# A change to a kernel

A Trainium2 kernel in Tile. Each change is traced through the code before it is run; then its result is given, and at the end why.

## The inputs

From the reference program:

~~~python
kernel_name = 'mk_flamingo_gated_d4_seqx_r8_2cd954'
~~~

The reference program's inputs, by name, type and shape:

~~~text
x: float32 [32, 64, 256]
ctx_2048: float32 [32, 64, 256]
mask_BxS2_bk0: bool [32, 64]
g_xattn: float32 [4]
g_ffn: float32 [4]
L0_ffn_gate_w: float32 [8, 256]
L0_ffn_w1: float32 [8, 256, 176]
L0_ffn_w3: float32 [8, 256, 176]
L0_ffn_w2: float32 [8, 176, 256]
L0_ffn_sw1: float32 [256, 352]
L0_ffn_sw3: float32 [256, 352]
L0_ffn_sw2: float32 [352, 256]
L1_xattn_Wq: float32 [256, 256]
L1_xattn_Wg: float32 [256, 256]
L1_xattn_bg: float32 [256]
L1_xattn_Wkv: float32 [512, 256]
L1_xattn_Wo: float32 [256, 256]
L1_ffn_router_w: float32 [8, 256]
L1_ffn_gate_w: float32 [8, 512, 256]
L1_ffn_up_w: float32 [8, 512, 256]
L1_ffn_down_w: float32 [8, 256, 512]
L2_xattn_Wq: float32 [256, 256]
L2_xattn_Wk: float32 [64, 256]
L2_xattn_Wv: float32 [64, 256]
L2_xattn_Wfc: float32 [256, 256]
L2_xattn_bfc: float32 [256]
L2_ffn_W1: float32 [7, 256, 256]
L2_ffn_Wg: float32 [7, 256, 256]
L2_ffn_W2: float32 [7, 256, 256]
L2_ffn_Ws1: float32 [256, 256]
L2_ffn_Wsg: float32 [256, 256]
L2_ffn_Ws2: float32 [256, 256]
L2_ffn_gate_w: float32 [256, 7]
L2_ffn_gate_b: float32 [7]
L2_ffn_biases: float32 [7]
L3_xattn_decay: float32 []
L3_xattn_W_in: float32 [256, 256]
L3_xattn_b_in: float32 [256]
L3_xattn_W_out: float32 [256, 256]
L3_xattn_b_out: float32 [256]
L3_xattn_gamma: float32 [256]
L3_xattn_beta: float32 [256]
L3_ffn_w1: float32 [1024, 256]
L3_ffn_w2: float32 [256, 1024]
~~~

## The kernel

This version passes the check below. Parts that the changes do not touch are left out, as marked.

~~~python
import math
from contextlib import ExitStack, contextmanager
import concourse.bass as bass
import concourse.tile as tile
from concourse import mybir
from concourse.masks import make_identity
F32 = mybir.dt.float32
F32R = mybir.dt.float32r
F16 = mybir.dt.float16
BF16 = mybir.dt.bfloat16
I32 = mybir.dt.int32
I8 = mybir.dt.int8
# ... lines 13 to 15 left out
AX = mybir.AxisListType
PSUM = bass.MemoryType.PSUM
DRAM = bass.MemoryType.DRAM
P = 128
D = 256
NT = 16
TOK = NT * P
G = 4
GT = NT // G
BIG = 1.0e30
LN_EPS = 1e-5
class K:
    def __init__(self, tc, ctx, a, out, upto=8, only=None):
# ... lines 29 to 31 left out
        self.const = e(tc.tile_pool(name="const", bufs=1))
        self.wk = e(tc.tile_pool(name="wk", bufs=2))
        self.sm = e(tc.tile_pool(name="sm", bufs=4))
        self.ps = e(tc.tile_pool(name="ps", bufs=2, space=PSUM))
        self.dr = e(tc.tile_pool(name="dr", bufs=1, space=DRAM))
    def pool(self, name, bufs=2, side=None):
        return self.tc.tile_pool(name=name, bufs=bufs, reuse_waits="tile", **({"side": side} if side else {}))
# ... lines 39 to 68 left out
    def load_split(self, pool, name, src, parts, cols, eng_hi="act", eng_lo="dve", step=512, dma=None):
# ... lines 70 to 72 left out
        for c0 in range(0, cols, step):
            n = min(step, cols - c0)
            st = self.wk.tile([P, step], F32, name="wstage", tag="wstage", bufs=2)
# ... lines 76 to 78 left out
    def setup(self):
        nc, a, const = self.nc, self.a, self.const
        self.X = const.tile([P, NT, D], F32, name="X")
# ... lines 82 to 91 left out
        self.tg = const.tile([P, 8], F32, name="tg")
# ... lines 93 to 150 left out
    def ln_group(self, g, dst, eng="pool"):
        nc = self.nc
        st = self.sm.tile([P, GT, 6], F32, name="st", tag="st")
# ... lines 154 to 170 left out
        return self.wk.tile([P, GT, D], F32, name="xn", tag="xn", bufs=2)
    def transpose_group(self, pl, xn, split=True, bufs=2):
# ... lines 173 to 187 left out
    def l0x(self):
        nc, a, tc = self.nc, self.a, self.tc
        with self.pool("l0x") as pl:
# ... lines 191 to 207 left out
            nc.vector.tensor_scalar(valg, val, self.tg[:, 0:1], None, ALU.mult)
            for g in range(G):
                xn = self.xn_tile()
                self.ln_group(g, xn)
                th, tl = self.transpose_group(pl, xn)
# ... lines 213 to 222 left out
                for i in range(GT):
                    t = g * GT + i
                    c = slice(i * P, (i + 1) * P)
# ... lines 226 to 230 left out
                    nc.vector.tensor_reduce(mx, s, AX.X, ALU.max)
# ... lines 232 to 235 left out
                    nc.scalar.activation(pr, s, AF.Exp, bias=nm, scale=1.0 / 16.0, accum_out=sm)
# ... lines 237 to 247 left out
                    nc.vector.scalar_tensor_tensor(self.X[:, t, :], o, rsg, self.X[:, t, :], ALU.mult, ALU.add)
    def route(self, keep, sel, E, KK, NB, all_be=False):
        with self.pool("rt", 2, "right") as pl:
            return self.route_in(keep, pl, sel, E, KK, NB, all_be)
    def route_in(self, keep, pl, sel, E, KK, NB, all_be):
        nc, V = self.nc, self.nc.vector
# ... lines 254 to 258 left out
        def bc(x):
            return x.unsqueeze(1).to_broadcast([P, E, NT])
        rev = self.revidx[:, 0:E, :]
        oh = []
        cur = sel
        for k in range(KK):
            m = keep.tile([P, NT], F32, name=f"m{k}", bufs=1)
            V.tensor_reduce(m, over_e(cur), AX.X, ALU.max)
            eq = t3("eq")
            V.tensor_tensor(eq, cur, bc(m), ALU.is_equal)
# ... lines 269 to 271 left out
            V.tensor_reduce(m2, over_e(pr), AX.X, ALU.max)
            o = keep.tile([P, E, NT], F32, name=f"oh{k}", bufs=1)
            V.tensor_tensor(o, pr, bc(m2), ALU.is_equal)
            oh.append((o, m))
            if k < KK - 1:
# ... lines 277 to 279 left out
        ohs = t3("ohs", BF16)
        if KK == 2:
            V.tensor_tensor(ohs, oh[0][0], oh[1][0], ALU.add)
        else:
            o2 = t3("ohs2")
            V.tensor_tensor(o2, oh[0][0], oh[1][0], ALU.add)
            V.tensor_tensor(ohs, o2, oh[2][0], ALU.add)
        rp = self.p_f([P, 2, P])
        flat = ohs.rearrange("p e t -> p (e t)")
# ... lines 289 to 301 left out
        W = (NB + 7) // 8
        R = P if all_be else 1
        eb1 = eb[0:R, 0 : E - 1].unsqueeze(1).to_broadcast([R, W * 8, E - 1])
        ib = self.iota[0:R, 0 : W * 8].unsqueeze(2).to_broadcast([R, W * 8, E - 1])
        ge = pl.tile([R, W * 8, E - 1], F32, name="ge", bufs=1)
        V.tensor_tensor(ge, ib, eb1, ALU.is_ge)
        be = keep.tile([R, W * 8], F32, name="be", bufs=1)
        V.tensor_reduce(be, ge, AX.X, ALU.add)
        bs = pl.tile([1, W, 8], F32, name="bs", bufs=1)
        V.tensor_tensor(
            bs, be[0:1].rearrange("o (w i) -> o w i", i=8), self.pow8.unsqueeze(1).to_broadcast([1, W, 8]), ALU.mult
        )
        wd = pl.tile([1, W], F32, name="wd", bufs=1)
        V.tensor_reduce(wd, bs, AX.X, ALU.add)
        words = keep.tile([1, W], I32, name="words", bufs=1)
        V.tensor_copy(words, wd)
        s1 = t3("s1")
        V.tensor_tensor(fl(s1), fl(inc), rp[:, 1, 0:N], ALU.subtract)
        s2 = t3("s2")
        V.tensor_tensor(fl(s2), fl(s1), rp[:, 0, 0:N], ALU.add)
        s3 = t3("s3")
        bb = base.unsqueeze(2).to_broadcast([P, E, NT])
        V.scalar_tensor_tensor(s3, bb, 128.0, s2, ALU.mult, ALU.add)
        slot = pl.tile([P, KK, NT], F32, name="slot", bufs=1)
        for k in range(KK):
            q = t3(f"q{k}")
            V.tensor_tensor(q, oh[k][0], s3, ALU.mult)
            V.tensor_reduce(slot[:, k, :], over_e(q), AX.X, ALU.add)
        hii = pl.tile([P, KK, NT], I32, name="hii", bufs=1)
        V.tensor_scalar(hii, slot, 1.0 / 128.0, -0.498, ALU.mult, ALU.add)
        hif = pl.tile([P, KK, NT], F32, name="hif", bufs=1)
        V.tensor_copy(hif, hii)
        lof = pl.tile([P, KK, NT], F32, name="lof", bufs=1)
        V.scalar_tensor_tensor(lof, hif, -128.0, slot, ALU.mult, ALU.add)
        pm = self.p_f([P, 2, NB])
        for k in range(KK):
            B = pl.tile([P, NT, 2, NB], F16, name="permB", bufs=2)
            e = B[:, :, 1, :]
            V.tensor_tensor(
                e, self.iota[:, 0:NB].unsqueeze(1).to_broadcast([P, NT, NB]), hif[:, k, :].unsqueeze(2).to_broadcast([P, NT, NB]), ALU.is_equal
            )
            nc.gpsimd.tensor_tensor(B[:, :, 0, :], e, self.tokid1.unsqueeze(2).to_broadcast([P, NT, NB]), ALU.mult)
            if k != 1:
                nc.gpsimd.tensor_scalar(e, e, float(k), 0.0, ALU.mult, ALU.add)
            for t in range(0, NT, 4):
                A = pl.tile([P, 4, P], F16, name="permA", bufs=3)
                V.tensor_tensor(
                    A, self.iota.unsqueeze(1).to_broadcast([P, 4, P]), lof[:, k, t : t + 4].unsqueeze(2).to_broadcast([P, 4, P]), ALU.is_equal
                )
                for i in range(4):
                    nc.tensor.matmul(
                        pm, A[:, i, :], B[:, t + i], start=k == 0 and t + i == 0, stop=k == KK - 1 and t + i == NT - 1
                    )
        pc = pl.tile([P, 2, NB], F32, name="pc", bufs=1)
        V.tensor_copy(pc, pm)
        idx = keep.tile([P, NB], I32, name="idx", bufs=1)
        V.tensor_scalar(idx, pc[:, 0, :], -1.0, 0.0, ALU.add, ALU.max)
        r1 = pl.tile([P, NB], F32, name="r1", bufs=1)
        V.scalar_tensor_tensor(r1, pc[:, 1, :], float(TOK), pc[:, 0, :], ALU.mult, ALU.add)
        r2 = pl.tile([P, NB], F32, name="r2", bufs=1)
# ... lines 362 to 368 stand in the diff
    def put(self, yd, dst, b, ys):
        i = self.nc.gpsimd.indirect_dma_start(yd[:, :], bass.IndirectOffsetOnAxis(ap=dst[:, b : b + 1], axis=0), ys, None)
        i = getattr(i, "ins", i)
        key = f"rows{self._no}"
# ... lines 373 to 388 stand in the diff
        return v[-1] if isinstance(v, tuple) else v
    def block_expert(self, vals, b, strides, emax):
        pe = self.nc.tensor
        g, i = b // 8, b % 8
        r = pe.alloc_register(name=f"be{self.uid()}")
# ... lines 394 to 396 left out
        for s in strides:
            q = pe.alloc_register(name=f"bs{self.uid()}")
# ... lines 399 to 401 left out
    def uid(self):
        self._u = getattr(self, "_u", 0) + 1
        return self._u
    def l0_weights(self, wp):
        nc, a = self.nc, self.a
        sh, sl = self.load_split(wp, "sw", a["l0_sw"], P, 2 * 712)
        s2 = wp.tile([P, 3, D], F32, name="s2")
        nc.sync.dma_start(s2, a["l0_sw2"])
        wh, wl = self.load_split(wp, "w13", a["l0_w13"], P, 8 * 2 * 352)
        w2 = wp.tile([88, 8, 2, D], F32, name="w2")
        nc.sync.dma_start(w2, a["l0_w2"])
        return sh, sl, s2, wh, wl, w2
    def l0f_front(self, pa, pl, weights):
        nc, a = self.nc, self.a
        E, KK, NB = 8, 2, 39
# ... lines 417 to 430 stand in the diff
            th, tl = xT[g]
            m1, o1, o3 = ((104, 0, 360), (128, 104, 456), (128, 232, 584))[c]
# ... lines 433 to 439 left out
            if c == 0:
                lt = pa.tile([P, 512], F32, name="lt")
                nc.scalar.copy(lt[96:104, :], p1[96:104, :])
# ... lines 443 to 445 left out
                V.tensor_copy(lg[:, :, g * GT : (g + 1) * GT].rearrange("p e t -> p t e"), tp)
            s = pa.tile([P, 512], F32, name="ssl", bufs=2)
            nc.scalar.activation(s[0:m3], p1[0:m3], AF.Silu)
            h = pa.tile([P, 512], F32, name="shd", bufs=6)
            V.tensor_tensor(h[0:m3], s[0:m3], p3[0:m3], ALU.mult)
# ... lines 451 to 458 stand in the diff
            for i in range(GT):
                t = g * GT + i
                o = self.p_o([P, D])
                for c in range(3):
# ... lines 463 to 477 stand in the diff
        mm = nc.tensor.matmul
        wqh, wql = self.load_split(pl, "wq", a["l1_wq"], P, 512)
# ... lines 480 to 493 left out
        V.tensor_copy(msk[:, 0:P].rearrange("p (h e) -> p h e", e=16), self.hmask.unsqueeze(2).to_broadcast([P, 8, 16]))
# ... lines 495 to 501 left out
        def kv_part(g):
            for i in range(GT):
# ... lines 504 to 509 left out
                c = slice(0, P)
# ... lines 511 to 520 left out
                nc.scalar.copy(v[:, :, 0:P], kv[:, D:512].rearrange("p (c n) -> p c n", c=2))
                for b in range(2):
                    r = slice(b * 64, (b + 1) * 64)
                    s = self.p_f([P, 2, 136])
                    for c2 in range(2):
                        mm(s[:, c2, :], fk[r, c2 * P : (c2 + 1) * P], v[r, c2, :], start=True, stop=True)
                    km = pl.tile([P, 2, 136], F32, name="kvm", bufs=16)
                    V.tensor_tensor(km, s, msk.unsqueeze(1).to_broadcast([P, 2, 136]), ALU.mult)
                    kvm[t, b] = km
        def q_part(g, pq):
            xn = self.xn_tile()
            self.ln_group(g, xn)
            th, tl = self.transpose_group(pq, xn)
            fq = []
            for m in range(2):
                c = slice(m * P, (m + 1) * P)
# ... lines 537 to 546 left out
            for i in range(GT):
                t = g * GT + i
                c = slice(i * P, (i + 1) * P)
# ... lines 550 to 555 left out
                nc.scalar.activation(tz, z, AF.Tanh, scale=0.5)
                n = self.p_o([P, 2, 136])
                for b in range(2):
                    r = slice(b * 64, (b + 1) * 64)
                    for c2 in range(2):
                        mm(n[r, c2, :], fq[c2][:, i * P + b * 64 : i * P + (b + 1) * 64], kvm[t, b][:, c2, :], start=True, stop=True, tile_position=(0, b * 64))
                dn = self.sm.tile([P, 2, 8], F32, name="dn", tag="dn")
                V.tensor_scalar(dn, n[:, :, P:136], 1e-6, 2.0, ALU.add, ALU.mult)
                rd = self.sm.tile([P, 2, 8], F32, name="rd", tag="rd")
                V.reciprocal(rd, dn)
                at = pq.tile([P, 2, 8, 16], F32, name="at")
                V.tensor_tensor(
                    at, n[:, :, 0:P].rearrange("p c (h e) -> p c h e", e=16), rd.unsqueeze(3).to_broadcast([P, 2, 8, 16]), ALU.mult
# ... lines 569 to 575 left out
                nc.scalar.copy(aT, tp)
# ... lines 577 to 579 left out
                V.scalar_tensor_tensor(self.X[:, t, :], o, self.tg[:, 1:2], self.X[:, t, :], ALU.mult, ALU.add)
        return kv_part, q_part
    def ternary(self, pl, src, n, dst, cols=1024, keep=None, bufs=2):
        nc, V = self.nc, self.nc.vector
        sc = (keep or pl).tile([P, n], F32, name=f"tsc{self.uid()}", bufs=1)
        ps = self.p_f([P, n])
        for i in range(n):
# ... lines 587 to 597 left out
            V.tensor_scalar(dst[:, i, :], q, 1.0, -1.0, ALU.min, ALU.max)
# ... lines 599 to 603 left out
    def l1f_front(self, pa, pl, weights):
        nc, a, tc = self.nc, self.a, self.tc
        E, KK, NB, I = 8, 2, 39, 512
        V, mm = nc.vector, nc.tensor.matmul
# ... lines 608 to 614 stand in the diff
            xn = self.xn_tile()
            self.ln_group(g, xn)
            am = self.sm.tile([P, GT], F32, name="am", tag="am")
            V.tensor_reduce(am, xn, AX.X, ALU.max, apply_absolute_value=True)
            V.tensor_scalar(am, am, 1e-5, None, ALU.max)
            rs = self.sm.tile([P, GT], F32, name="ars", tag="ars")
            V.reciprocal(rs, am)
# ... lines 622 to 633 stand in the diff
                mm(l, rw[:, k, :], xT[:, k, :], start=k == 0, stop=k == 1)
            lt = pa.tile([E, 512], F32, name="lt")
            nc.scalar.copy(lt, l)
            tp = self.p_tp([P, GT, E])
# ... lines 638 to 645 stand in the diff
        V.tensor_tensor(cg[:, 0, :], cg[:, 0, :], scv[:, 1, :], ALU.mult)
        V.tensor_copy(cg[:, 1, :], scv[:, 2, :])
        W8 = be.shape[1]
        eq = pl.tile([P, W8, E], F32, name="beq", bufs=1)
        V.tensor_tensor(
            eq, be.unsqueeze(2).to_broadcast([P, W8, E]), self.iota[:, 0:E].unsqueeze(1).to_broadcast([P, W8, E]), ALU.is_equal
        )
        bsc = pl.tile([P, 2, W8], F32, name="bsc", bufs=1)
        for j in range(2):
# ... lines 655 to 668 stand in the diff
        vals = self.load_words(words, NB)
        wf = wt.rearrange("p a b -> p (a b)")
        st = {}
        L = 3
        for b in range(NB + L):
            if b >= L:
                q = st[b - L]
                t2 = self.p_tp([P, 4, P])
                for c in range(4):
                    nc.tensor.transpose(t2[:, c, :], q["z"][:, c * P : (c + 1) * P], self.ident)
# ... lines 679 to 685 stand in the diff
                    nc.tensor.transpose(tp[:, k, :], xg[:, k * 64 : (k + 1) * 64].bitcast(BF16), self.ident_bf)
                xT = pl.tile([P, 2, P], BF16, name="xbT", bufs=3)
                nc.scalar.copy(xT, tp)
                st[b] = dict(xT=xT, xg=xg)
            if 1 <= b <= NB:
                q = st[b - 1]
                xT, xg = q["xT"], q["xg"]
# ... lines 693 to 701 left out
                nc.scalar.activation(r2, r, AF.Square)
                z = pl.tile([P, 512], F32, name="zz", bufs=3)
# ... lines 704 to 722 stand in the diff
            if b >= L:
                q = st[b - L]
                y = self.p_o([P, D])
                for c in range(4):
                    mm(y, zT[:, c, :], wf[:, bass.ds(q["e1"] + (2048 + c * D), D)], start=c == 0, stop=c == 3)
                ys = pl.tile([P, D], F32, name="ys")
# ... lines 729 to 735 stand in the diff
        V.tensor_tensor(d, ohs[1][1], ohs[0][1], ALU.subtract)
        ex = pl.tile([P, NT], F32, name="wex", bufs=1)
        nc.scalar.activation(ex, d, AF.Exp)
        dn = pl.tile([P, NT], F32, name="wdn", bufs=1)
# ... lines 740 to 748 stand in the diff
        V, mm = nc.vector, nc.tensor.matmul
        R8 = 1.0 / math.sqrt(8.0)
# ... lines 751 to 757 left out
        V.tensor_scalar(bf, bf, self.tg[:, 2:3], None, ALU.mult)
# ... lines 759 to 775 left out
        def kv_part(g):
# ... lines 777 to 788 left out
            nc.scalar.copy(kh[0:64], kv[0:64])
            nc.scalar.copy(kh[64:128], kv[0:64])
            kl = pl.tile([80, 512], F32R, name="kl", bufs=4)
            V.tensor_tensor(kl[0:64], kv[0:64], kh[0:64].bitcast(F32), ALU.subtract)
            V.tensor_copy(kl[64:80], self.onesf[64:80, 0:1].to_broadcast([16, 512]))
            vT = pk.tile([P, 512], F32, name="vT2", bufs=1)
            nc.scalar.copy(vT[64:128], kv[64:128])
# ... lines 796 to 802 left out
            for par in range(2):
                r = slice(par * 64, (par + 1) * 64)
                nc.gpsimd.memset(vb[r, :, :, par * 16 + 8 : par * 16 + 16], 1.0)
                for bp in range(2):
                    V.tensor_copy(vbv[r, :, bp, :, par * 16 : par * 16 + 8], tpv[bp * 64 : bp * 64 + 64, :, :, par, :])
# ... lines 808 to 810 left out
        def tokens(pq, before):
            st, TU = {}, {}
            def queries(u):
                g, h = u // 2, u % 2
                if h == 0:
# ... lines 816 to 818 left out
                    for i in range(GT):
                        x = self.X[:, g * GT + i, :]
                        nc.gpsimd.tensor_tensor(x, x, bf, ALU.add)
                xn = self._xn2
# ... lines 823 to 825 left out
                for k in range(2):
                    for i in range(2):
                        nc.tensor.transpose(tp[:, k, i * P : (i + 1) * P], xn[:, 2 * h + i, k * P : (k + 1) * P], self.ident)
                self.split(tp, th, tl)
                T = pq.tile([P, 4, 4, 64], F32R, name="qT", bufs=2)
                U = pq.tile([80, 4, 4, 64], F32R, name="qU", bufs=2)
                q = self.p_big([P, 2, 256])
                for m in range(2):
                    c = slice(m * P, (m + 1) * P)
                    for k in range(2):
                        self.mm3(q[:, m, :], wqh[:, k, c], wql[:, k, c], th[:, k, :], tl[:, k, :], k == 0, k == 1)
                for jj in range(2):
                    r = slice(jj * 64, jj * 64 + 64)
                    qv = q[r].rearrange("p m (b q) -> p m b q", b=4)
                    v = lambda x: x.rearrange("p b (m j) q -> p m b j q", m=2)[:, :, :, jj, :]
                    nc.scalar.copy(v(T[0:64]), qv)
# ... lines 842 to 844 left out
            def scores(b):
                g, bb = b // 8, b % 8
                c = slice(bb * 64, (bb + 1) * 64)
                T, U = TU[b // 4]
                T, U = T[:, b % 4], U[:, b % 4]
                kb1 = pq.tile([P, 8, 64], F32R, name="kb1", bufs=3)
                kb2 = pq.tile([80, 8, 64], F32R, name="kb2", bufs=3)
                for kb, mk, kk, n in ((kb1, mA, KH, P), (kb2, mB, KL, 80)):
                    nc.gpsimd.tensor_tensor(
                        kb, mk.unsqueeze(2).to_broadcast([n, 8, 64]), kk[g][:, c].bitcast(F32).unsqueeze(1).to_broadcast([n, 8, 64]), ALU.mult
                    )
                mx = self.sm.tile([P, 2, 8], F32, name="mx2", tag="mx2")
                for jp in range(2):
# ... lines 858 to 860 left out
                    V.tensor_reduce(mx[:, jp, :], s, AX.X, ALU.max)
# ... lines 862 to 866 left out
                st[b] = (T, U, kb1, kb2, nm)
            def weights(b):
                T, U, kb1, kb2, nm = st[b]
# ... lines 870 to 872 left out
                nc.scalar.copy(U[64:80], tp.rearrange("r p (j q) -> r (p j) q", j=2))
                pt = pq.tile([P, 4, 4, 64], F32, name="pt", bufs=2)
                for h in range(2):
                    s = self.p_big([P, 2, 4, 64])
                    for i in range(2):
                        gs = slice(2 * (2 * h + i), 2 * (2 * h + i) + 2)
                        mm(s[:, i], kb1[:, gs, :].rearrange("p g k -> p (g k)"), T, start=True, stop=False)
                        mm(s[:, i], kb2[:, gs, :].rearrange("p g k -> p (g k)"), U, start=False, stop=True)
                    nc.scalar.activation(pt[:, 2 * h : 2 * h + 2], s, AF.Exp, scale=R8)
                st[b] = pt
            def values(b):
                g, bb = b // 8, b % 8
                pt = st.pop(b)
# ... lines 886 to 888 left out
                for pr in range(4):
                    r = slice(pr * 32, (pr + 1) * 32)
                    mm(av[r], VB[g][:, bb, pr, :], pt[:, pr], start=True, stop=True, tile_position=(0, pr * 32))
                nc.scalar.copy(self._av[:, :, b % 2, :], av)
                if b % 2:
                    st["av", b // 2] = self._av
            def divide(t):
                av = st.pop(("av", t))
# ... lines 897 to 899 left out
                rd = self.sm.tile([P, 4, 8], F32, name="rd2", tag="rd2")
                V.reciprocal(rd, tp[:, :, :, 8])
                at = pq.tile([P, 8, 4, 8], F32, name="at2", bufs=2)
                V.tensor_tensor(
                    at.rearrange("p g j e -> p j g e"), tp[:, :, :, 0:8], rd.unsqueeze(3).to_broadcast([P, 4, 8, 8]), ALU.mult
                )
                st["at", t] = at
            def out(t):
                at = st.pop(("at", t)).rearrange("p g j e -> p (g j e)")
# ... lines 909 to 912 left out
                nc.scalar.copy(aT, t2)
# ... lines 914 to 916 left out
                V.scalar_tensor_tensor(self.X[:, t, :], o, self.tg[:, 2:3], self.X[:, t, :], ALU.mult, ALU.add)
            NBT = 8 * G
            TU[0] = queries(0)
            for b in range(NBT + 5):
# ... lines 921 to 928 left out
                if b >= 4 and b % 2 == 0 and (b - 4) // 2 < NT:
                    divide((b - 4) // 2)
# ... lines 931 to 937 stand in the diff
        st = {}
        for b in range(NB + 2):
            if b >= 2:
                hm = st[b - 2]["hm"]
                t2 = self.p_tp([CH, 2, P])
                for c in range(2):
                    nc.tensor.transpose(t2[:, c, :], hm[:, c * CH : (c + 1) * CH], self.ident)
# ... lines 945 to 951 stand in the diff
                    nc.tensor.transpose(tp[:, k, :], xg[:, k * P : (k + 1) * P], self.ident)
# ... lines 953 to 959 stand in the diff
                e1, q["e2"] = self.block_expert(vals, b - 1, (4 * I, 2 * D), E - 1)
                h = self.p_big([P, 2 * I])
                for k in range(2):
                    s = bass.ds(e1 + k * 2 * I, 2 * I)
                    self.mm3(h, xh[:, k, :], xl[:, k, :], wh[:, s], wl[:, s], k == 0, k == 1)
                s = pl.tile([P, I], F32, name="bsl", bufs=2)
                nc.scalar.activation(s, h[:, 0:I], AF.Silu)
                hm = pl.tile([P, I], F32, name="bhm", bufs=2)
                V.tensor_tensor(hm, s, h[:, I : 2 * I], ALU.mult)
                q["hm"] = hm
            if b >= 2:
                e2 = st[b - 2]["e2"]
                y = self.p_o([P, D])
# ... lines 973 to 979 stand in the diff
        gh, gl = self.load_split(wp, "g2", a["l2_gw"], P, 16)
        sh, sl = self.load_split(wp, "s2w", a["l2_sw"], P, 1024)
        s2 = wp.tile([P, 2, D], F32, name="s2b", bufs=1)
        nc.sync.dma_start(s2, a["l2_sw2"])
        wh, wl = self.load_split(wp, "e13", a["l2_w13"], P, 7 * 1024)
        return gh, gl, sh, sl, s2, wh, wl
    def l2f_front(self, pa, pl, weights):
        nc, a = self.nc, self.a
        E, KK, NB, I = 7, 3, 54, 256
        V, mm = nc.vector, nc.tensor.matmul
        gh, gl, sh, sl, s2, _, _ = weights
        w2 = pl.tile([P, E * 2 * D], F32, name="e2", bufs=1)
        nc.sync.dma_start(w2, a["l2_w2"])
        gb = pl.tile([P, 2, E], F32, name="gb", bufs=1)
# ... lines 994 to 1007 stand in the diff
            for k in range(2):
                self.mm3(l, ghv[:, k, :], glv[:, k, :], th[:, k, :], tl[:, k, :], k == 0, k == 1)
            lt = pa.tile([8, 512], F32, name="lt")
            nc.scalar.copy(lt, l)
# ... lines 1012 to 1014 left out
            V.tensor_tensor(
                lg[:, :, g * GT : (g + 1) * GT].rearrange("p e t -> p t e"), tp[:, :, 0:E], gb[:, 0, :].unsqueeze(1).to_broadcast([P, GT, E]), ALU.add
# ... lines 1017 to 1019 left out
        ote = lambda x: x.rearrange("p e t -> p t e")
        bce = lambda x: x.unsqueeze(1).to_broadcast([P, E, NT])
        m = pl.tile([P, NT], F32, name="pm", bufs=1)
        V.tensor_reduce(m, ote(lg), AX.X, ALU.max)
        d = t3("pd")
        V.tensor_tensor(d, lg, bce(m), ALU.subtract)
        ex = t3("pe")
        nc.scalar.activation(ex, d, AF.Exp)
        sm = pl.tile([P, NT], F32, name="psm", bufs=1)
        V.tensor_reduce(sm, ote(ex), AX.X, ALU.add)
        rs = pl.tile([P, NT], F32, name="prs", bufs=1)
        V.reciprocal(rs, sm)
        pb = t3("pb")
# ... lines 1033 to 1051 stand in the diff
            for c in range(2):
                p1, p3 = self.p_big([P, 512]), self.p_big([P, 512])
# ... lines 1054 to 1061 left out
            for i in range(GT):
                t = g * GT + i
                o = self.p_o([P, D])
# ... lines 1065 to 1079 stand in the diff
        self.sum_h = keep.tile([32, D], F32R, name="sum_h")
        self.sum_l = keep.tile([32, D], F32R, name="sum_l")
        with self.pool("l3s") as pl:
# ... lines 1083 to 1085 left out
            nc.scalar.activation(kk, kd, AF.Tanh, scale=0.5)
            V.tensor_scalar(kk, kk, 1.0, 0.5, ALU.add, ALU.mult)
            kb = pl.tile([P, 64], F32, name="kb", bufs=1)
            V.tensor_copy(kb, kk.to_broadcast([P, 64]))
# ... lines 1090 to 1100 left out
            V.tensor_reduce(wt, pw, AX.X, ALU.add)
# ... lines 1102 to 1120 left out
            V.tensor_reduce(gs, geo, AX.X, ALU.add)
# ... lines 1122 to 1134 left out
            s1 = lin(u, wi)
            s1b = pl.tile([32, D], F32, name="s1b", bufs=1)
            V.scalar_tensor_tensor(s1b, bi, gs[0:32], s1, ALU.mult, ALU.add)
# ... lines 1138 to 1141 left out
    def l3_prep(self, const):
        nc, a, tc = self.nc, self.a, self.tc
        V = nc.vector
        self.l3_summary(const)
        self.w31 = const.tile([P, 2, 1024], BF16, name="w31")
        self.w32 = const.tile([P, 8, D], BF16, name="w32")
        self.gm = const.tile([P, D], F32, name="gm")
        self.bt = const.tile([P, D], F32, name="bt")
        with self.pool("l3p", 1) as pl:
            f = lambda w: w.rearrange("p a b -> p (a b)").unsqueeze(1)
            self.sc31 = self.ternary(pl, a["l3_w1"], 1, f(self.w31), 2048, keep=const, bufs=1)
            self.sc32 = self.ternary(pl, a["l3_w2"], 1, f(self.w32), 2048, keep=const, bufs=1)
            nc.sync.dma_start(self.gm, a["l3_gamma"].partition_broadcast(P))
            nc.sync.dma_start(self.bt, a["l3_beta"].partition_broadcast(P))
            V.tensor_scalar(self.gm, self.gm, self.tg[:, 3:4], None, ALU.mult)
            V.tensor_scalar(self.bt, self.bt, self.tg[:, 3:4], None, ALU.mult)
            self.ind = const.tile([32, NT, 2], F32, name="ind")
# ... lines 1159 to 1163 left out
    def group_stats(self, y, fast=False):
        V = self.nc.vector
        st = self.sm.tile([P, GT, 6], F32, name="st", tag="st")
        mv = self.sm.tile([P, GT, 2], F32, name="mv", tag="mv")
        for i in range(GT):
            V.bn_stats(st[:, i, :], y[:, i, :])
            V.bn_aggr(mv[:, i, :], st[:, i, :])
# ... lines 1171 to 1175 left out
    def l3(self, before):
        nc, a, tc = self.nc, self.a, self.tc
        V, mm = nc.vector, nc.tensor.matmul
        MAGIC = 12582912.0
        ov = self.out.rearrange("(t p) d -> p t d", p=P)
        with self.pool("l3") as pl:
            def attn(g):
                before(g)
                xg = self.X[:, g * GT : (g + 1) * GT, :]
                rstd, _ = self.group_stats(xg)
                y = pl.tile([P, GT, D], F32, name="y3")
                for i in range(GT):
                    t = g * GT + i
                    ind = pl.tile([32, 2, 64], F32R, name="indt")
                    V.tensor_copy(ind, self.ind[:, t, :].unsqueeze(2).to_broadcast([32, 2, 64]))
# ... lines 1191 to 1194 left out
                    V.scalar_tensor_tensor(y[:, i, :], self.X[:, t, :], rstd[:, i : i + 1], s, ALU.mult, ALU.add)
                r2, n2 = self.group_stats(y)
                for i in range(GT):
                    x = self.X[:, g * GT + i, :]
                    yn = pl.tile([P, D], F32, name="yn", bufs=3)
                    nc.scalar.activation(yn, y[:, i, :], AF.Identity, bias=n2[:, i : i + 1], scale=r2[:, i : i + 1])
                    yg = pl.tile([P, D], F32, name="yg3", bufs=3)
                    nc.gpsimd.tensor_tensor(yg, yn, self.gm, ALU.mult)
                    nc.gpsimd.tensor_tensor(x, x, self.bt, ALU.add)
                    V.tensor_tensor(x, x, yg, ALU.add)
            def norm(g):
                xn = self.xn_tile()
                rstd, nmr = self.group_stats(self.X[:, g * GT : (g + 1) * GT, :])
                for i in range(GT):
                    nc.scalar.activation(
                        xn[:, i, :], self.X[:, g * GT + i, :], AF.Identity, bias=nmr[:, i : i + 1], scale=rstd[:, i : i + 1]
                    )
                am = self.sm.tile([P, GT], F32, name="am", tag="am")
                V.tensor_reduce(am, xn, AX.X, ALU.max, apply_absolute_value=True)
# ... lines 1214 to 1217 left out
                s1 = self.sm.tile([P, GT], F32, name="s31", tag="s31")
                V.tensor_scalar(s1, am, self.sc31, 1.0 / 127.0, ALU.mult, ALU.mult)
                return xn, rs, s1
            def f1(i, xn, rs, s1):
                xq = pl.tile([P, D], F32, name="xq3")
                V.tensor_scalar(xq, xn[:, i, :], rs[:, i : i + 1], MAGIC, ALU.mult, ALU.add)
                tp = self.p_tp([P, 2, P])
                for k in range(2):
                    nc.tensor.transpose(tp[:, k, :], xq[:, k * P : (k + 1) * P], self.ident)
                xT = pl.tile([P, 2, P], BF16, name="xT4")
                nc.scalar.activation(xT, tp, AF.Copy, bias=-MAGIC)
                h = pl.tile([P, 2, 512], F32, name="h3", bufs=3)
                for n in range(2):
# ... lines 1231 to 1233 left out
                    nc.scalar.activation(h[:, n, :], p, AF.Gelu, scale=s1[:, i : i + 1])
# ... lines 1235 to 1240 left out
                ysc = self.sm.tile([P, 1], F32, name="ys3", tag="ys3", bufs=6)
# ... lines 1242 to 1273 left out
    def build(self):
        nc, n = self.nc, self.upto
        R = "right"
# ... lines 1277 to 1329 left out
def layout(inputs):
# ... lines 1331 to 1344 left out
    sw = np.concatenate([sw1[:, 256:], gw.T, sw1[:, :256], sw3[:, 256:], sw3[:, :256]], axis=1)
# ... lines 1346 to 1406 left out
~~~

## The check

Each version is built for the chip and then run in the instruction-level simulator with its race detector on. The run must end, and the outputs must be finite and agree with the reference within bounds. A version can fail by a data race, a semaphore race, a deadlock, NaN or inf, wrong values, a read of memory that it has not written, or a refusal by the build. The simulator fills memory that was never written with NaN and refuses most reads of bytes that still belong to an earlier tile. Tile gives a tile its slot at its first write; tiles of one tag take their slots in the order in which the code first writes them, while other ready work may be reordered; a deadlock over slots is found when the kernel is built.

## Change 1, to the kernel above

~~~diff
--- before.py
+++ after.py
@@ -362,7 +362,10 @@
         V.scalar_tensor_tensor(r2, pc[:, 0, :], 0.5, self.spare[:, 0:NB], ALU.is_lt, ALU.mult)
         dst = keep.tile([P, NB], I32, name="dst", bufs=1)
         V.scalar_tensor_tensor(dst, r1, -1.0, r2, ALU.add, ALU.add)
-        return oh, dst, idx, words, be
+        which = keep.tile([P, NB, KK], F32, name="which", bufs=1)
+        for k in range(KK):
+            V.tensor_scalar(which[:, :, k], pc[:, 1, :], float(k), None, ALU.is_equal)
+        return oh, dst, idx, words, be, which
     def rows_out(self, KK, NB):
         self._no = getattr(self, "_no", 0) + 1
         return self.dr.tile([3 * TOK + NB * P, D], F32, name=f"yd{self._no}")
@@ -373,16 +376,24 @@
         if b:
             self.tc.declare_no_dep(i, group=key, reason="rows of one layer are disjoint")
         self.tc.add_to_no_dep_group(key, i)
-    def combine(self, pl, g, yd, w, KK):
+    def combine(self, pl, g, yd, KK):
         nc = self.nc
         rows = yd[0 : KK * TOK, :].rearrange("(k t p) d -> p k t d", k=KK, p=P)
-        for t in range(g * GT, (g + 1) * GT):
+        ts = slice(g * GT, (g + 1) * GT)
+        if g:
+            for k in range(KK):
+                nc.gpsimd.dma_start(self.X[:, ts, :], rows[:, k, ts, :], accum_op=ALU.add)
+            return
+        for t in range(GT):
             yg = pl.tile([P, KK, D], F32, name="yg", bufs=2)
             nc.sync.dma_start(yg, rows[:, :, t, :])
             for k in range(KK):
-                nc.vector.scalar_tensor_tensor(
-                    self.X[:, t, :], yg[:, k, :], w[:, k, t : t + 1], self.X[:, t, :], ALU.mult, ALU.add
-                )
+                nc.vector.tensor_tensor(self.X[:, t, :], yg[:, k, :], self.X[:, t, :], ALU.add)
+    def slot_weight(self, row, which, b, KK):
+        o = self.sm.tile([P, KK], F32, name="swo", tag="swo")
+        w = self.sm.tile([P, 1], F32, name="sw", tag="sw", bufs=6)
+        self.nc.vector.tensor_tensor_reduce(o, row, which[:, b, :], 1.0, 0.0, ALU.mult, ALU.add, w)
+        return w
     def load_words(self, words, NB):
         W = (NB + 7) // 8
         v = self.nc.values_load_multi_w_load_instructions(words[0:1, 0:W], engines=[self.nc.tensor.engine])
@@ -417,14 +428,14 @@
         V = nc.vector
         sh, sl, s2, _, _, _ = weights
         shv, slv = sh.rearrange("p (k n) -> p k n", k=2), sl.rearrange("p (k n) -> p k n", k=2)
-        xd = self.dr.tile([TOK, D], F32, name="xd0")
+        xd = self.dr.tile([TOK, D + KK], F32, name="xd0")
         xdv = xd.rearrange("(t p) d -> p t d", p=P)
         xT = []
         lg = pl.tile([P, E, NT], F32, name="lg", bufs=1)
         for g in range(G):
             xn = self.xn_tile()
             self.ln_group(g, xn)
-            nc.sync.dma_start(xdv[:, g * GT : (g + 1) * GT, :], xn)
+            nc.sync.dma_start(xdv[:, g * GT : (g + 1) * GT, 0:D], xn)
             xT.append(self.transpose_group(pa, xn, bufs=4))
         hid = {}
         def gemm1(g, c):
@@ -451,8 +462,9 @@
             hid[g, c] = h
         for g in range(G):
             gemm1(g, 0)
-        ohs, dst, idx, words, _ = self.route(pl, lg, E, KK, NB)
+        ohs, dst, idx, words, _, which = self.route(pl, lg, E, KK, NB)
         w = self.top2_weights(pl, ohs, self.tg[:, 4:5])
+        nc.sync.dma_start(xdv[:, :, D : D + KK], w)
         for g in range(G):
             for c in (1, 2):
                 gemm1(g, c)
@@ -463,15 +475,15 @@
                     m = 96 if c == 0 else 128
                     nc.tensor.matmul(o, hid[g, c][0:m, i * P : (i + 1) * P], s2[0:m, c, :], start=c == 0, stop=c == 2)
                 V.scalar_tensor_tensor(self.X[:, t, :], o, self.tg[:, 4:5], self.X[:, t, :], ALU.mult, ALU.add)
-        return xd, dst, idx, words, w
+        return xd, dst, idx, words, which
     def l0f_blocks(self, pl, weights, routed):
         E, KK, NB, I = 8, 2, 39, 176
         _, _, _, wh, wl, w2 = weights
-        xd, dst, idx, words, w = routed
+        xd, dst, idx, words, which = routed
         yd = self.rows_out(KK, NB)
         with self.pool("blk", 2, "right") as bp:
-            self.silu_blocks(bp, E, NB, I, xd, yd, dst, idx, words, wh, wl, w2.rearrange("p e c d -> p (e c d)"))
-        return yd, w, KK
+            self.silu_blocks(bp, E, KK, NB, I, xd, yd, dst, idx, words, which, wh, wl, w2.rearrange("p e c d -> p (e c d)"))
+        return yd, KK
     def l1x(self, pl):
         nc, a = self.nc, self.a
         V = nc.vector
@@ -608,7 +620,7 @@
         wt, sc = weights
         rw = pl.tile([P, 2, E], F32, name="rw", bufs=1)
         nc.sync.dma_start(rw, a["l1_rw"])
-        xd = self.dr.tile([TOK, 130], F32, name="xd1")
+        xd = self.dr.tile([TOK, 132], F32, name="xd1")
         xdv = xd.rearrange("(t p) d -> p t d", p=P)
         lg = pl.tile([P, E, NT], F32, name="lg", bufs=1)
         for g in range(G):
@@ -622,12 +634,14 @@
             V.tensor_scalar(rs, rs, 127.0, None, ALU.mult)
             xq = pa.tile([P, GT, 130], F32, name="xq")
             V.tensor_scalar(xq[:, :, 128:129], am.unsqueeze(2), 1.0 / 127.0, None, ALU.mult)
-            V.memset(xq[:, :, 129:130], 0.0)
+            sx = xq[:, :, 128:129]
+            V.tensor_tensor(xq[:, :, 129:130], sx, sx, ALU.mult)
+            V.tensor_tensor(xq[:, :, 129:130], xq[:, :, 129:130], sx, ALU.mult)
             for i in range(GT):
                 q8 = pa.tile([P, D], I8, name="q8")
                 V.tensor_scalar(q8, xn[:, i, :], rs[:, i : i + 1], None, ALU.mult)
                 V.tensor_copy(xq[:, i, 0:P].bitcast(BF16), q8)
-            nc.sync.dma_start(xdv[:, g * GT : (g + 1) * GT, :], xq)
+            nc.sync.dma_start(xdv[:, g * GT : (g + 1) * GT, 0:130], xq)
             xT = self.transpose_group(pa, xn, split=False, bufs=1)
             l = self.p_big([E, 512])
             for k in range(2):
@@ -638,8 +652,9 @@
             for i in range(GT):
                 nc.tensor.transpose(tp[:, i, :], lt[:, i * P : (i + 1) * P], self.ident[0:E, 0:E])
             V.tensor_copy(lg[:, :, g * GT : (g + 1) * GT].rearrange("p e t -> p t e"), tp)
-        ohs, dst, idx, words, be = self.route(pl, lg, E, KK, NB, all_be=True)
+        ohs, dst, idx, words, be, which = self.route(pl, lg, E, KK, NB, all_be=True)
         w = self.top2_weights(pl, ohs, self.tg[:, 5:6])
+        nc.sync.dma_start(xdv[:, :, 130 : 130 + KK], w)
         cg = pl.tile([P, 2, E], F32, name="cg", bufs=1)
         scv = sc.rearrange("p (e m) -> p m e", m=3)
         V.tensor_tensor(cg[:, 0, :], scv[:, 0, :], scv[:, 0, :], ALU.mult)
@@ -655,14 +670,16 @@
             ep = pl.tile([P, W8, E], F32, name="bep", bufs=1)
             V.tensor_tensor(ep, eq, cg[:, j, :].unsqueeze(1).to_broadcast([P, W8, E]), ALU.mult)
             V.tensor_reduce(bsc[:, j, :], ep, AX.X, ALU.add)
-        return xd, dst, idx, words, w, bsc
+        V.tensor_scalar(bsc[:, 0, :], bsc[:, 0, :], 127.0, None, ALU.mult)
+        V.tensor_scalar(bsc[:, 1, :], bsc[:, 1, :], 1.0 / 127.0, None, ALU.mult)
+        return xd, dst, idx, words, which, bsc
     def l1f_blocks(self, pl, weights, routed):
         nc = self.nc
         E, KK, NB, I = 8, 2, 39, 512
         V, mm = nc.vector, nc.tensor.matmul
         MAGIC = 12582912.0
         wt, _ = weights
-        xd, dst, idx, words, w, bsc = routed
+        xd, dst, idx, words, which, bsc = routed
         bx = ExitStack()
         pl = bx.enter_context(self.pool("blk", 2, "right"))
         yd = self.rows_out(KK, NB)
@@ -679,7 +696,7 @@
                 zT = pl.tile([P, 4, P], BF16, name="zT")
                 nc.scalar.activation(zT, t2, AF.Copy, bias=-MAGIC)
             if b < NB:
-                xg = pl.tile([P, 130], F32, name="xg", bufs=6)
+                xg = pl.tile([P, 132], F32, name="xg", bufs=6)
                 nc.gpsimd.indirect_dma_start(xg, None, xd[:, :], bass.IndirectOffsetOnAxis(ap=idx[:, b : b + 1], axis=0))
                 tp = self.p_tp([P, 2, P], BF16)
                 for k in range(2):
@@ -704,19 +721,17 @@
                 V.tensor_tensor(z, r2, hu, ALU.mult)
                 zm = self.sm.tile([P, 1], F32, name="zm", tag="zm")
                 V.tensor_reduce(zm, z, AX.X, ALU.max, apply_absolute_value=True)
-                sx = xg[:, 128:129]
-                c2 = self.sm.tile([P, 1], F32, name="c2", tag="c2")
-                V.tensor_tensor(c2, sx, sx, ALU.mult)
-                C = self.sm.tile([P, 1], F32, name="cC", tag="cC")
-                V.scalar_tensor_tensor(C, c2, sx, bsc[:, 0, b - 1 : b], ALU.mult, ALU.mult)
-                M = self.sm.tile([P, 1], F32, name="cM", tag="cM")
-                V.tensor_scalar(M, zm, C, 1e-5, ALU.mult, ALU.max)
-                rM = self.sm.tile([P, 1], F32, name="rM", tag="rM")
+                def s1(name, bufs=4):
+                    return self.sm.tile([P, 1], F32, name=name, tag=name, bufs=bufs)
+                C, zC, M, rM, f, y1, ysc = s1("cC"), s1("zC"), s1("cM"), s1("rM"), s1("ff"), s1("y1"), s1("ysc", 6)
+                w = self.slot_weight(xg[:, 130 : 130 + KK], which, b - 1, KK)
+                V.tensor_tensor(C, xg[:, 129:130], bsc[:, 0, b - 1 : b], ALU.mult)
+                V.tensor_tensor(zC, zm, C, ALU.mult)
+                V.tensor_scalar(M, zC, 1.0 / 127.0, 1e-5, ALU.mult, ALU.max)
                 V.reciprocal(rM, M)
-                f = self.sm.tile([P, 1], F32, name="ff", tag="ff")
-                V.tensor_scalar(f, C, rM, 127.0, ALU.mult, ALU.mult)
-                ysc = self.sm.tile([P, 1], F32, name="ysc", tag="ysc")
-                V.tensor_scalar(ysc, M, bsc[:, 1, b - 1 : b], 1.0 / 127.0, ALU.mult, ALU.mult)
+                V.tensor_tensor(f, C, rM, ALU.mult)
+                V.tensor_tensor(y1, M, bsc[:, 1, b - 1 : b], ALU.mult)
+                V.tensor_tensor(ysc, y1, w, ALU.mult)
                 zq = pl.tile([P, 512], F32, name="zq", bufs=3)
                 V.tensor_scalar(zq, z, f, MAGIC, ALU.mult, ALU.add)
                 q["z"], q["ysc"] = zq, ysc
@@ -729,7 +744,7 @@
                 nc.scalar.activation(ys, y, AF.Copy, scale=q["ysc"])
                 self.put(yd, dst, b - L, ys)
         bx.close()
-        return yd, w, KK
+        return yd, KK
     def top2_weights(self, pl, ohs, tg):
         nc, V = self.nc, self.nc.vector
         d = pl.tile([P, NT], F32, name="wd1", bufs=1)
@@ -740,9 +755,9 @@
         V.tensor_scalar(dn, ex, 1.0, None, ALU.add)
         rd = pl.tile([P, NT], F32, name="wrd", bufs=1)
         V.reciprocal(rd, dn)
-        w = self.const.tile([P, 2, NT], F32, name=f"wgt{self.uid()}")
-        V.tensor_scalar(w[:, 0, :], rd, tg, None, ALU.mult)
-        V.tensor_tensor(w[:, 1, :], w[:, 0, :], ex, ALU.mult)
+        w = pl.tile([P, NT, 2], F32, name="wgt", bufs=1)
+        V.tensor_scalar(w[:, :, 0], rd, tg, None, ALU.mult)
+        V.tensor_tensor(w[:, :, 1], w[:, :, 0], ex, ALU.mult)
         return w
     def l2x(self, pl, pk):
         nc, a = self.nc, self.a
@@ -931,7 +946,7 @@
                 if b >= 5 and b % 2 and (b - 5) // 2 < NT:
                     out((b - 5) // 2)
         return kv_part, tokens
-    def silu_blocks(self, pl, E, NB, I, xd, yd, dst, idx, words, wh, wl, w2f):
+    def silu_blocks(self, pl, E, KK, NB, I, xd, yd, dst, idx, words, which, wh, wl, w2f):
         nc, V = self.nc, self.nc.vector
         CH = I // 2
         vals = self.load_words(words, NB)
@@ -945,7 +960,7 @@
                 hT = pl.tile([CH, 2, P], F32, name="bhT", bufs=2)
                 V.tensor_copy(hT, t2)
             if b < NB:
-                xg = pl.tile([P, D], F32, name="xg", bufs=4)
+                xg = pl.tile([P, D + KK], F32, name="xg", bufs=4)
                 nc.gpsimd.indirect_dma_start(xg, None, xd[:, :], bass.IndirectOffsetOnAxis(ap=idx[:, b : b + 1], axis=0))
                 tp = self.p_tp([P, 2, P])
                 for k in range(2):
@@ -953,7 +968,7 @@
                 xh = pl.tile([P, 2, P], F32R, name="xh", bufs=2)
                 xl = pl.tile([P, 2, P], F32R, name="xl", bufs=2)
                 self.split(tp, xh, xl)
-                st[b] = dict(x=(xh, xl))
+                st[b] = dict(x=(xh, xl), w=self.slot_weight(xg[:, D : D + KK], which, b, KK))
             if 1 <= b <= NB:
                 q = st[b - 1]
                 xh, xl = q["x"]
@@ -973,7 +988,7 @@
                 for c in range(2):
                     nc.tensor.matmul(y, hT[:, c, :], w2f[:, bass.ds(e2 + c * D, D)], start=c == 0, stop=c == 1)
                 ys = pl.tile([P, D], F32, name="ys", bufs=2)
-                nc.scalar.copy(ys, y)
+                nc.scalar.activation(ys, y, AF.Copy, scale=st[b - 2]["w"])
                 self.put(yd, dst, b - 2, ys)
     def l2_weights(self, wp):
         nc, a = self.nc, self.a
@@ -994,14 +1009,14 @@
         nc.sync.dma_start(gb[:, 0, :], a["l2_gb"].partition_broadcast(P))
         nc.sync.dma_start(gb[:, 1, :], a["l2_bias"].partition_broadcast(P))
         ghv, glv, shv, slv = [w.rearrange("p (k n) -> p k n", k=2) for w in (gh, gl, sh, sl)]
-        xd = self.dr.tile([TOK, D], F32, name="xd2")
+        xd = self.dr.tile([TOK, D + KK], F32, name="xd2")
         xdv = xd.rearrange("(t p) d -> p t d", p=P)
         lg = pl.tile([P, E, NT], F32, name="lg", bufs=1)
         xT = []
         for g in range(G):
             xn = self.xn_tile()
             self.ln_group(g, xn)
-            nc.sync.dma_start(xdv[:, g * GT : (g + 1) * GT, :], xn)
+            nc.sync.dma_start(xdv[:, g * GT : (g + 1) * GT, 0:D], xn)
             xT.append(self.transpose_group(pa, xn, bufs=4))
             th, tl = xT[g]
             l = self.p_big([8, 512])
@@ -1033,19 +1048,20 @@
         V.tensor_tensor(pb, ex, bce(rs), ALU.mult)
         sel = t3("sel")
         V.tensor_tensor(sel, pb, gb[:, 1, :].unsqueeze(2).to_broadcast([P, E, NT]), ALU.add)
-        ohs, dst, idx, words, _ = self.route(pl, sel, E, KK, NB)
-        w = self.const.tile([P, KK, NT], F32, name="wgt3")
+        ohs, dst, idx, words, _, which = self.route(pl, sel, E, KK, NB)
+        w = pl.tile([P, NT, KK], F32, name="wgt", bufs=1)
         for k in range(KK):
             q = t3("wq")
             V.tensor_tensor(q, ohs[k][0], pb, ALU.mult)
-            V.tensor_reduce(w[:, k, :], ote(q), AX.X, ALU.add)
+            V.tensor_reduce(w[:, :, k], ote(q), AX.X, ALU.add)
         ws = pl.tile([P, NT], F32, name="wsum", bufs=1)
-        V.tensor_tensor(ws, w[:, 0, :], w[:, 1, :], ALU.add)
-        V.tensor_tensor(ws, ws, w[:, 2, :], ALU.add)
+        V.tensor_tensor(ws, w[:, :, 0], w[:, :, 1], ALU.add)
+        V.tensor_tensor(ws, ws, w[:, :, 2], ALU.add)
         rw = pl.tile([P, NT], F32, name="wrec", bufs=1)
         V.reciprocal(rw, ws)
         V.tensor_scalar(rw, rw, self.tg[:, 6:7], None, ALU.mult)
-        V.tensor_tensor(w, w, rw.unsqueeze(1).to_broadcast([P, KK, NT]), ALU.mult)
+        V.tensor_tensor(w, w, rw.unsqueeze(2).to_broadcast([P, NT, KK]), ALU.mult)
+        nc.sync.dma_start(xdv[:, :, D : D + KK], w)
         for g in range(G):
             th, tl = xT[g]
             hid = []
@@ -1065,15 +1081,15 @@
                 for c in range(2):
                     mm(o, hid[c][:, i * P : (i + 1) * P], s2[:, c, :], start=c == 0, stop=c == 1)
                 V.scalar_tensor_tensor(self.X[:, t, :], o, self.tg[:, 6:7], self.X[:, t, :], ALU.mult, ALU.add)
-        return xd, dst, idx, words, w, w2
+        return xd, dst, idx, words, which, w2
     def l2f_blocks(self, pl, weights, routed):
         E, KK, NB, I = 7, 3, 54, 256
         _, _, _, _, _, wh, wl = weights
-        xd, dst, idx, words, w, w2 = routed
+        xd, dst, idx, words, which, w2 = routed
         yd = self.rows_out(KK, NB)
         with self.pool("blk", 2, "right") as bp:
-            self.silu_blocks(bp, E, NB, I, xd, yd, dst, idx, words, wh, wl, w2)
-        return yd, w, KK
+            self.silu_blocks(bp, E, KK, NB, I, xd, yd, dst, idx, words, which, wh, wl, w2)
+        return yd, KK
     def l3_summary(self, keep):
         nc, a, tc = self.nc, self.a, self.tc
         V, mm = nc.vector, nc.tensor.matmul
~~~

### Trace

1. Hunks in order.
- `route_in`: new `which` [P, NB, KK] in `keep`, from `pc[:, 1, :]`; sixth return value.
- `combine`: loses `w`. Group 0 loads `yg` and adds. Groups 1 to 3 issue a `gpsimd` DMA with `accum_op=ALU.add` into `self.X`.
- `slot_weight`: new, tags `swo` (4 slots) and `sw` (6).
- `l0f_front`, `l0f_blocks`: `xd0` rows of 258, `w` stored in columns 256:258, return tuples change.
- `l1f_front`: `xd1` rows of 132, column 129 holds the cube of the scale, `w` in 130:132, `bsc` scaled.
- `l1f_blocks`: `xg` width 132; one-column chain rewritten with `zC`, `y1`, `w`; `ysc` gets 6 slots.
- `top2_weights`: `w` moves from `const` to `pl`, layout [P, NT, 2].
- `silu_blocks`: `xg` width D + KK, weight in `st[b]`, scaled `ys`.
- `l2f_front`, `l2f_blocks`: rows of 259, `w` [P, NT, 3], return tuples.

2. `which`. Does `pc[:, 1, :]` really hold k? Plane 1 of `B` is `e`, a one-hot. For k = 0 it is multiplied by 0, for k = 1 it is left, for k = 2 it is doubled. The matmul accumulates exact small numbers, so a filled slot gives 0, 1 or 2. Plane 0 is `tokid1` times the one-hot, read before the in-place scaling of `e`. An empty slot gives (0, 0): `idx` becomes max(-1, 0) = 0, `which` selects k = 0, and `r2` sends its row to the spare part. A finite unused row results. `pm` is copied to SBUF as `pc` before any of these reads, and `which` lives in `keep`, which outlives the `rt` pool. The comparison to `float(k)` is exact.

3. Row layout in DRAM. `xdv` maps token t*128 + p to [p, t]. `w` is [P, NT, KK], so [p, t, k] lands in row t*128 + p, column D + k. For layer 0, group 0 writes columns 0:256 of rows 0 to 511, group 3 those of rows 1536 to 2047; the weight DMA writes 256:258 of all 2048 rows. A gather of `xd[:, :]` takes 258 columns into `xg` [P, 258], all written. Layer 1: columns 0:130 come from `xq` and 130:132 from `w`, 132 in all. Layer 2: 256 + 3 = 259. Nothing unwritten is gathered.

The weight DMA stands before the blocks in program order and goes to the same DRAM tile that the gather reads, so Tile puts a semaphore wait between them. Each run is 8 or 12 bytes: 2048 runs over 16 engines is 128 apiece, far below the 65,535 that the Trainium skill's DMA page gives as the limit. It is slow but legal.

4. `w` in `pl` instead of `const`. Could its slot be reused while the DMA reads it? It has a name and one slot in each front pass. Its reader is the DMA just after, and a release depends on all accessors. In layer 2, `w[:, :, 0]`, `w[:, :, 1]` and `w[:, :, 2]` are filled by the k loop. `rw.unsqueeze(2)` broadcasts [P, NT] to [P, NT, KK]. The in-place product uses equal element order. This matches the new layout.

5. `slot_weight`. `o` [P, KK], `row` [P, KK] and `which[:, b, :]` [P, KK] agree. The arguments are scale 1.0, scalar 0.0, mult, add, then the accumulator `w`. The result is the sum over k of row[k]*which[k], the weight of the slot's own k. All operands are F32 in SBUF with start partition 0. Whether the builder accepts exactly this argument order is not shown; nothing printed contradicts it.

6. Slots. In `silu_blocks` the weight of block b is written in trip b and read in trip b + 2. At b = 0 and 1 weights 0 and 1 are live; at b = 2, weight 2 is written after the transposes and weight 0 is read by the `ys` activation; at b = 40 the last one, 38, is read. Three live of six. `swo` is dead at once. `xg` has four slots and its readers, transposes and weight, are both in trip b. The last block is 53 for layer 2, read at trip 55. No cycle.

In layer 1, `ysc` of block b - 1 is written in trip b and read in trip b + 2. About three are live, with six slots. `xg` of block b - 1 is last read in trip b, with six slots. `s1(...)` creates seven tiles before any is written. If a slot were taken at creation that might matter, but each tag appears once per trip and the slot comes at first write. This closes.

7. Layer 1 arithmetic. Old: C = sx³·bsc0, M = max(zm·C, 1e-5), f = 127·C/M, ysc = M·bsc1/127. New: `bsc[:, 0, :]` carries 127, so C' = 127·C. `zC` = zm·C', times 1/127 gives zm·C, so M is unchanged. f = C'·rM = 127·C/M. `y1` = M·(bsc1/127), then times w. The same up to rounding. Is the cube safe? `am` is at least 1e-5, so sx is at least 7.9e-8 and the cube about 4.9e-22, a normal fp32. `V.tensor_tensor(xq[:, :, 129:130], sx, sx, ALU.mult)` replaces the memset, so the column is written before its in-place second product. Consecutive dependent Vector operations need a wait, which Tile generates. The bf16 data occupies fp32 columns 0:128 only.

8. `ys` scaling. `nc.scalar.activation(ys, y, AF.Copy, scale=st[b - 2]["w"])` reads PSUM with a [P, 1] scale, the form of `scale=q["ysc"]` in layer 1. The row stored is w·y, and the sum over k is then plain. In layer 1 the weight enters only after z is quantised, so quantisation is untouched. The X update is the same sum in exact arithmetic.

9. `combine` for g >= 1. `rows[:, k, ts, :]` is [128, 4, 256]; `self.X[:, ts, :]` is [128, 4, 256]. Accumulation is permitted only on the GpSimd-issued path, which is the one used. The SBUF side takes partitions from dim 0 and no element is named twice within one DMA. For g = 1, k = 0 and k = 1 both read and write X[:, 4:8, :]. The Trainium skill's DMA page warns that an accumulating DMA beside another access of the same bytes loses writes, and that queue order does not help. Is there a wait? Both are traced with X[:, ts, :] as output, so a write-after-write dependency exists, and Tile turns it into a wait on the first DMA's completion. Earlier shared-expert updates of X by Vector and the next layer's reads are ordered likewise. No no-dep declaration covers these DMAs: `declare_no_dep` is called only in `put`, and a reader of `yd` is not in that group.

Could the Pool queue block itself? An accumulate waits for the puts issued before it and for Vector writes already traced; none needs a later Pool instruction. It is float32 to float32, with 1 KiB runs, 512 per side. That is 32 per engine.

10. Callers. `combine(self, pl, g, yd, KK)` takes what the blocks now return, `yd, KK`. The call lines in `build` are left out, so a call that unpacks the tuple cannot be confirmed. The old return order `yd, w, KK` matched the old parameter order, consistent with star unpacking. All three `route` calls unpack six values, and all three routed tuples match their receivers.

11. Space. Per partition, `which` adds 312 bytes or 648 in layer 2, `w` 128 or 192, `sm` a few hundred with padding; `const` gives up its weight tiles. Growth is small and the total cannot be formed.

12. Weighing. Indices, layouts, lifetimes and scale factors close. The riskiest new access is the second accumulating DMA onto X[:, ts, :]. It closes because both name `self.X[:, ts, :]` as output and Tile waits on completion. What remains is builder acceptance of `tensor_tensor_reduce`, the hidden call lines and unseen space. The forecast is that the version passes.

Verdict before the run: it passes the check (chance of passing: 77 in 100).

### Result

The version passed the check.

## Why change 1 passed

A near version produced NaN or inf:

~~~text
NonfiniteError: xd0_973 has 256 nan elements, 0.7692307692307693% of the runs that the gather moves
~~~

From that version to this one:

~~~diff
--- before.py
+++ after.py
@@ -429,5 +429,5 @@
         sh, sl, s2, _, _, _ = weights
         shv, slv = sh.rearrange("p (k n) -> p k n", k=2), sl.rearrange("p (k n) -> p k n", k=2)
-        xd = self.dr.tile([TOK, D + 4], F32, name="xd0")
+        xd = self.dr.tile([TOK, D + KK], F32, name="xd0")
         xdv = xd.rearrange("(t p) d -> p t d", p=P)
         xT = []
@@ -961,5 +961,5 @@
                 V.tensor_copy(hT, t2)
             if b < NB:
-                xg = pl.tile([P, D + 4], F32, name="xg", bufs=4)
+                xg = pl.tile([P, D + KK], F32, name="xg", bufs=4)
                 nc.gpsimd.indirect_dma_start(xg, None, xd[:, :], bass.IndirectOffsetOnAxis(ap=idx[:, b : b + 1], axis=0))
                 tp = self.p_tp([P, 2, P])
@@ -1010,5 +1010,5 @@
         nc.sync.dma_start(gb[:, 1, :], a["l2_bias"].partition_broadcast(P))
         ghv, glv, shv, slv = [w.rearrange("p (k n) -> p k n", k=2) for w in (gh, gl, sh, sl)]
-        xd = self.dr.tile([TOK, D + 4], F32, name="xd2")
+        xd = self.dr.tile([TOK, D + KK], F32, name="xd2")
         xdv = xd.rearrange("(t p) d -> p t d", p=P)
         lg = pl.tile([P, E, NT], F32, name="lg", bufs=1)
~~~

Each gather copies a whole row, so the easiest place to break is a row column that nobody writes. In layer 0, `xdv[:, g * GT : (g + 1) * GT, 0:D]` fills 256 columns and `nc.sync.dma_start(xdv[:, :, D : D + KK], w)` fills 2 more. `xd = self.dr.tile([TOK, D + KK], F32, name="xd0")` makes the row exactly 258 wide, and `xg` matches it.

The near version kept the two writes but made the row D + 4 = 260 wide. Columns 258 and 259 stayed unwritten. One gather moves 128 rows, so 128 x 2 = 256 NaN elements out of 128 x 260 = 33280, which is 0.769 %, both numbers of the message. It names `xd0_973`.

No use of those two columns is printed: the transposes take columns up to D, `slot_weight` takes `D : D + KK`. The gather itself was refused.

The rule comes from the check: memory never written is NaN, and the message counts it in what the gather moves. Layer 2 at width 260 would have left one column unwritten, 128 elements per gather (not run). Layer 1 closes with 130 + 2 = 132.

The order of the weight write, the gather and the accumulating DMAs is left to Tile's semaphores; the race detector reported nothing.

On a chip. No chip run of this version is shown, and a pass in the simulator leaves that open.

The trace in hindsight. The forecast was right. Step 3 decided it: it added the written columns to 258, 132 and 259 and compared them with the gathered widths, which is the very count that the near version fails. None of it is false. Step 12 ranked the second accumulating DMA as the riskiest access; the near run shows the row width as a fault actually met, and step 3 had closed it. Doubts that the result settles for the build and simulator: the argument order of `tensor_tensor_reduce` (step 5, left open), the calls of `combine` in the left-out part of `build` (step 10, inferred from the old return order), and the space total that step 11 could not form. Step 9's claim that no accumulate needs a later Pool instruction also rested partly on left-out lines.

To carry over. When columns are added to a DRAM row that an indirect gather copies whole, add up the columns written in each layer and compare the sum with the row width, including columns that no printed instruction reads afterwards.
